# A change to a kernel

A Trainium2 kernel in raw Bass. Each change is traced through the code before it is run; then its result is given, and at the end why.

## The inputs

The reference program's inputs, by name, type and shape:

~~~text
L0_attn_x: float32 [16, 512, 256]
L0_attn_in_w: float32 [1024, 256]
L0_attn_conv_w: float32 [512, 1, 4]
L0_attn_conv_b: float32 [512]
L0_attn_xproj_w: float32 [48, 512]
L0_attn_dt_w: float32 [512, 16]
L0_attn_dt_b: float32 [512]
L0_attn_A_log: float32 [512, 16]
L0_attn_D: float32 [512]
L0_attn_out_w: float32 [256, 512]
L0_ffn_w1_w: float32 [1024, 256]
L0_ffn_w1_s: float32 [1024]
L0_ffn_w2_w: float32 [1024, 256]
L0_ffn_w2_s: float32 [1024]
L0_ffn_h1_w: float32 [1024, 1024]
L0_ffn_h1_s: float32 [1024]
L0_ffn_h2_w: float32 [1024, 1024]
L0_ffn_h2_s: float32 [1024]
L0_ffn_w3_w: float32 [256, 1024]
L0_ffn_w3_s: float32 [256]
~~~

## The kernel

This version passes the check below. Parts that the changes do not touch are left out, as marked.

~~~python
from contextlib import ExitStack
import concourse.bass as bass
from concourse import mybir
F32 = mybir.dt.float32
F32R = mybir.dt.float32r
I32 = mybir.dt.int32
ALU = mybir.AluOpType
ACT = mybir.ActivationFunctionType
P = 128
BATCH, SEQ, DIM = 16, 512, 256
INNER, STATES, RANK, TAPS, HIDDEN = 512, 16, 16, 4, 1024
KD = DIM // P
DC = INNER // P
HC = HIDDEN // P
TT = SEQ // P
TILES = STATES * DC
PAIRS = TILES // 2
DTC = RANK + STATES
EPS = 1e-5
C_CONVB, C_D, C_DTB, C_ALOG = TAPS, TAPS + 1, TAPS + 2, TAPS + 3
CHAN = TAPS + 3 + STATES
L1_SLOTS, W3_SLOTS = HC // 2, 2
SLOTS = L1_SLOTS + 2 * HC + W3_SLOTS
SLOT_COLS = HC * P
ENTRY_COLS = SLOT_COLS // 2
RING = 4
HALVES = 4 * HC
QUARTERS = 2 * W3_SLOTS
T_XT, T_RES, T_OUT, T_ADD, T_STATS, T_NORM, T_X1T = (0, 1), (2, 4, 6, 8), (11, 12, 15, 16), (13, 17), 18, 19, (20, 21)
E_W3, E_SCALE, E_ADD, E_STATS, E_NORM = (11, 12, 13, 14), (13, 15), (14, 16), 17, 18
A_L1 = 22
A_HI, A_LO = 2, 3
HALF_AT = [33, 34, 35, 36, 37, 38, 40, 41, 42, 43, 44, 45, 47, 48, 49, 50,
           54, 55, 56, 57, 58, 59, 61, 62, 63, 64, 65, 66, 68, 69, 70, 71]
GELU_AT = {39: (0, 1, 2), 46: (3, 4, 5), 51: (6, 7), 60: (8, 9, 10), 67: (11, 12, 13), 72: (14, 15)}
HI_AT = {40: (0,), 41: (1,), 42: (2,), 47: (3,), 48: (4,), 49: (5,), 52: (6, 7),
         61: (8,), 62: (9,), 63: (10,), 68: (11,), 69: (12,), 70: (13,), 73: (14, 15)}
LO_AFTER = 1
F_XT, F_XX, F_DBL, F_DBL_OUT, F_BT, F_BT_OUT = (18, 19), (22, 24, 26, 28), 31, 32, 33, 34
F_DT, F_DU = (35, 37, 39, 41), (57, 58, 59, 60)
EXP_LEAD, B_LEAD, SCALE_LEAD = 3, 2, 6
PREP_AT = {2 * k: k for k in range(SLOTS)}
X32 = 4
SPLITS = 4
def build(nc, x, in_wT, chan, xproj_wT, dt_wT, out_wT, ffn_w, ffn_s, w3_s, ident_in, out):
    c_dram = nc.dram_tensor("c_rows", [BATCH, STATES, SEQ], F32, kind="Internal").ap()
    w_dram = nc.dram_tensor("split_weights", [2, SLOTS, P, SLOT_COLS], F32, kind="Internal").ap()
    with ExitStack() as ctx:
        def sb(name, shape, dt=F32):
            return ctx.enter_context(nc.sbuf_tensor(name, shape, dt))
        def sem(name):
            return ctx.enter_context(nc.semaphore(name))
        ident = sb("ident", [P, P])
        inw = sb("inw", [P, KD, 2 * INNER])
        outw = sb("outw", [P, DC, DIM])
        xprojw = sb("xprojw", [P, DC, DTC + STATES])
# ... lines 57 to 74 left out
        delta2 = sb("delta2", [P, 2, DC, SEQ])
        bT2 = sb("bT2", [P, 2, TT, STATES])
        du = sb("du", [P, DC, SEQ])
        duT = sb("duT", [P, TT, INNER])
        c_rows = sb("c_rows_sb", [P, 2, SEQ])
        dB = sb("dB", [P, 2, TT, INNER])
        dA = sb("dA", [P, 4, SEQ])
        hC = sb("hC", [P, 2, 2, SEQ])
        ring = sb("ring", [P, RING, ENTRY_COLS], F32R)
        x1 = sb("x1", [P, TT, DIM])
        ha_hi = sb("ha_hi", [P, HC, SEQ], F32R)
        ha_lo = sb("ha_lo", [P, HC, SEQ], F32R)
        hb_hi = sb("hb_hi", [P, HC, SEQ], F32R)
        hb_lo = sb("hb_lo", [P, HC, SEQ], F32R)
        gate = sb("gate", [P, 2, SEQ])
        x32 = sb("x32", [P, X32, SEQ])
        out_st = sb("out_st", [P, TT, DIM])
        stats = sb("stats", [P, 2, TT, 6])
        stats_seen = sb("stats_seen", [P, 2])
        mv = sb("mv", [P, 2, TT, 2])
        var_eps = sb("var_eps", [P, 2, TT])
        rstd = sb("rstd", [P, 2, TT])
        xdbl = xT[0:DTC, 0, :]
        x1T_hi, x1T_lo = hb_hi[:, 0:KD, :], hb_lo[:, 0:KD, :]
        sp_w = out_st[:].rearrange("p (a t) d -> p a (t d)", a=2)
        raw = x32[:].rearrange("p (s a) l -> p s (a l)", s=2)
        split_hi = ha_hi[:].rearrange("p (s a) l -> p s (a l)", s=SPLITS)
        split_lo = ha_lo[:].rearrange("p (s a) l -> p s (a l)", s=SPLITS)
        scan_ps = ctx.enter_context(nc.psum_tensor("scan_ps", [P, 4, SEQ], F32))
        ffn_ps = [ctx.enter_context(nc.psum_tensor(f"ffn_ps{i}", [P, SEQ], F32)) for i in range(3)]
        misc_ps = ctx.enter_context(nc.psum_tensor("misc_ps", [P, SEQ], F32))
        const_loaded = sem("const_loaded")
        raw_loaded = [sem(f"raw_loaded{i}") for i in range(2)]
        split_stored = [sem(f"split_stored{i}") for i in range(SPLITS)]
        xf_loaded = sem("xf_loaded")
        xr_loaded = sem("xr_loaded")
        c_stored = sem("c_stored")
        c_loaded = [sem(f"c_loaded{i}") for i in range(2)]
        ring_loaded = [sem(f"ring_loaded{i}") for i in range(RING)]
        out_stored = sem("out_stored")
        const_dve, const_exp, const_s12 = sem("const_dve"), sem("const_exp"), sem("const_s12")
# ... lines 116 to 122 left out
        xT_ready, conv_base, conv_taps = sem("xT_ready"), sem("conv_base"), sem("conv_taps")
        u_tanh, u_ready, xdbl_ready, bT_ready = sem("u_tanh"), sem("u_ready"), sem("xdbl_ready"), sem("bT_ready")
        dt_ready, sp_abs, sp_exp, sp_plus = sem("dt_ready"), sem("sp_abs"), sem("sp_exp"), sem("sp_plus")
        sp_lost, sp_ln, sp_max = sem("sp_lost"), sem("sp_ln"), sem("sp_max")
        delta_ready, du_ready, y_init = sem("delta_ready"), sem("du_ready"), sem("y_init")
# ... lines 128 to 131 left out
        y_gated, z_ready = sem("y_gated"), sem("z_ready")
        x1_ready, x1_hi, x1_lo = sem("x1_ready"), sem("x1_hi"), sem("x1_lo")
# ... lines 134 to 137 left out
        l1_tanh, l1_gate, l1_x32 = sem("l1_tanh"), sem("l1_gate"), sem("l1_x32")
# ... lines 139 to 141 left out
        CONST_LOADS, CONST_DVE = 8, 7
        FFN_TILES = 3 * HC
        def wait_past(eng, semaphore, value):
            if not (isinstance(value, int) and value <= 0):
                eng.wait_ge(semaphore, value)
        def rows(i, par):
            def row(k):
                if isinstance(i, int) and not 0 <= i + k < BATCH:
                    return None, None
                return i + k, (par + k) % 2
            return row(0), row(1), row(-1), row(-2)
        def main_loop(eng, iteration, *args):
            iteration(1, 1, *args)
            with eng.Fori(0, (BATCH - 4) // 2) as j:
                for h in range(2):
                    iteration(2 * j + (2 + h), h, *args)
            for i in range(BATCH - 2, BATCH + 2):
                iteration(i, i % 2, *args)
        def ring_entries(parts):
            halves = HC * parts
            w3 = halves + HALVES * parts
            return halves, w3, w3 + (QUARTERS if parts == 1 else TT * QUARTERS * parts)
        @block.sync
        def _(sp):
# ... lines 166 to 169 left out
            def load_front(r):
                wait_past(sp, pe_xT, r * KD)
                sp.dma_start(xf[:], x[r]).then_inc(xf_loaded, 16)
            def load_tail(i):
                wait_past(sp, x1_ready, i * TT)
                sp.dma_start(xt[:], x[i]).then_inc(xr_loaded, 16)
            def store_c(r):
                sp.wait_ge(xdbl_ready, r + 1)
                sp.dma_start(c_dram[r], xdbl[RANK:DTC, :]).then_inc(c_stored, 16)
            def store_parts(k):
                sp.wait_ge(split_lo_done, k + 1)
                for p, part in enumerate((split_hi, split_lo)):
                    sp.dma_start(w_dram[p, k], part[:, k % SPLITS, :].bitcast(F32)
                                 ).then_inc(split_stored[k % SPLITS], 16)
            def load_weights(f, entries, parts):
                first_half, first_w3, total = ring_entries(parts)
                for e in entries:
                    used = e - RING
                    if used < 0:
                        wait_past(sp, pe_w3, f * TT)
                    elif used < first_half:
                        sp.wait_ge(pe_l1, f * (2 * HC) + 2 * (used // parts + 1))
                    elif used < first_w3:
                        sp.wait_ge(pe_half, f * HALVES + ((used - first_half) // parts + 1))
                    else:
                        t, q = divmod((used - first_w3) // parts, QUARTERS)
                        if q == QUARTERS - 1:
                            sp.wait_ge(pe_w3, f * TT + (t + 1))
                        else:
                            sp.wait_ge(pe_quarter, f * (TT * (QUARTERS - 1)) + (t * (QUARTERS - 1) + q + 1))
                    if e < first_half:
                        half, part = divmod(e, parts)
                    elif e < first_w3:
                        half, part = divmod(e - first_half, parts)
                        half += HC
                    else:
                        half, part = divmod((e - first_w3) % (QUARTERS * parts), parts)
                        half += HC + HALVES
                    sp.dma_start(ring[:, e % RING, :].bitcast(F32),
                                 w_dram[part, half // 2][:, (half % 2) * ENTRY_COLS:(half % 2 + 1) * ENTRY_COLS]
                                 ).then_inc(ring_loaded[e % RING], 16)
            load_front(0)
            for k in range(2):
# ... lines 213 to 227 left out
            def iteration(i, par, parts):
                (_, _), (front, _), (tail, _), (end, _) = rows(i, par)
                first_half, first_w3, total = ring_entries(parts)
                if front is not None:
                    load_front(front)
                if end is not None:
                    load_weights(end, range(first_w3, total), parts)
                if tail is not None:
                    load_weights(tail, range(RING), parts)
                if end is not None:
                    sp.wait_ge(out_ready, end * TT + TT)
                    sp.dma_start(out[end], out_st[:]).then_inc(out_stored, 16)
                if tail is not None:
                    if not (isinstance(i, int) and i >= BATCH):
                        load_tail(i)
                    load_weights(tail, range(RING, first_half), parts)
                    mid = first_half + RING
                    load_weights(tail, range(first_half, mid), parts)
                    if front is not None:
                        store_c(front)
                    load_weights(tail, range(mid, first_w3), parts)
            with sp.If(general > 0):
                main_loop(sp, iteration, 2)
            with sp.Else():
                main_loop(sp, iteration, 1)
            sp.wait_ge(out_stored, 16 * BATCH)
            sp.wait_ge(c_stored, 16 * BATCH)
        @block.tensor
        def _(pe):
            pe.wait_ge(const_loaded, 16 * CONST_LOADS)
            pe.wait_ge(const_dve, CONST_DVE)
            def transposes(dst, src, n):
                for j in range(n):
                    mm = nc.tensor.transpose(dst[:, j * P:(j + 1) * P], src(j), ident[:])
                return mm
            def in_proj(col):
                for k in range(KD):
                    mm = nc.tensor.matmul(misc_ps[:], inw[:, k, col * P:(col + 1) * P], xT[:, k, :],
                                          start=(k == 0), stop=(k == KD - 1))
                return mm
            def b_tile(r, s):
                n, c = divmod(s, DC)
                if c == 0:
                    pe.wait_ge(dB_ready, r * (STATES * TT) + (n + 1) * TT)
                wait_past(pe, hC_done, r * PAIRS + ((s - 4) // 2 + 1))
                transposes(scan_ps[:, s % 4], lambda t: dB[:, n % 2, t, c * P:(c + 1) * P], TT
                           ).then_inc(pe_dBu, 1)
            def front_step(i, r, par, s, tail):
                if s in F_XT:
                    k = F_XT.index(s)
                    if k:
                        pe.wait_ge(xT_ready, r * KD + k)
                    else:
                        pe.wait_ge(xf_loaded, r * 16 + 16)
                        if tail is not None:
                            pe.wait_ge(z_ready, tail * 2 + 2)
                        else:
                            wait_past(pe, duT_ready, i * TT + TT)
                    transposes(misc_ps, lambda t: xf[:, t, k * P:(k + 1) * P], TT).then_inc(pe_xT, 1)
                if s in F_XX:
                    c = F_XX.index(s)
                    if c:
                        pe.wait_ge(conv_taps, r * (DC * (TAPS - 1)) + c * (TAPS - 1))
                    else:
                        pe.wait_ge(xT_ready, r * KD + KD)
                        if tail is not None:
                            pe.wait_ge(x1_lo, tail * KD + KD)
                    in_proj(c).then_inc(pe_xx, 1)
                if s == F_DBL:
                    pe.wait_ge(u_ready, r * DC + DC)
                    for c in range(DC):
                        mm = nc.tensor.matmul(misc_ps[0:DTC, :], xprojw[:, c, 0:DTC], y2[:, par, c, :],
                                              start=(c == 0), stop=(c == DC - 1))
                    mm.then_inc(pe_dbl, 1)
                if s == F_BT:
                    pe.wait_ge(xdbl_ready, r + 1)
                    for t in range(TT):
                        for c in range(DC):
                            mm = nc.tensor.matmul(misc_ps[:, t * STATES:(t + 1) * STATES],
                                                  y2[:, par, c, t * P:(t + 1) * P], xprojw[:, c, DTC:],
                                                  start=(c == 0), stop=(c == DC - 1))
                    mm.then_inc(pe_bT, 1)
                if s in F_DT:
                    c = F_DT.index(s)
                    if c:
                        pe.wait_ge(dt_ready, r * DC + c)
                    else:
                        pe.wait_ge(bT_ready, r + 1)
                    nc.tensor.matmul(misc_ps[:], dtw[:, c * P:(c + 1) * P], xdbl[0:RANK, :],
                                     start=True, stop=True).then_inc(pe_dt, 1)
                if s in F_DU:
                    t = F_DU.index(s)
                    if t:
                        pe.wait_ge(duT_ready, r * TT + t)
                    else:
                        pe.wait_ge(du_ready, r * DC + DC)
                    transposes(misc_ps, lambda c: du[:, c, t * P:(t + 1) * P], DC).then_inc(pe_duT, 1)
            def tail_step(r, par, s, front):
                if s in T_XT:
                    k = T_XT.index(s)
                    if k:
                        pe.wait_ge(tail_xT_ready, r * KD + k)
                    elif isinstance(r, int) and r == BATCH - 1:
                        pe.wait_ge(x1_lo, r * KD)
                    else:
                        pe.wait_ge(duT_ready, r * TT + 2 * TT)
                    if not k:
                        pe.wait_ge(xr_loaded, r * 16 + 16)
                    transposes(misc_ps, lambda t: xt[:, t, k * P:(k + 1) * P], TT).then_inc(pe_tail_xT, 1)
                if s in T_RES:
                    c = T_RES.index(s)
                    if c:
                        pe.wait_ge(v_ready, r * DC + c)
                    else:
                        pe.wait_ge(tail_xT_ready, r * KD + KD)
                    in_proj(DC + c).then_inc(pe_res, 1)
                if s in T_OUT:
                    t = T_OUT.index(s)
                    if t == 0:
                        pe.wait_ge(y_gated, r * DC + DC)
                    if t == 2:
                        pe.wait_ge(z_ready, r * 2 + 1)
                    for c in range(DC):
                        mm = nc.tensor.matmul(misc_ps[:, (t % 2) * DIM:(t % 2 + 1) * DIM],
                                              y2[:, par, c, t * P:(t + 1) * P], outw[:, c, :],
                                              start=(c == 0), stop=(c == DC - 1))
                    mm.then_inc(pe_out, 1)
                if s in T_X1T:
                    k = T_X1T.index(s)
                    if k:
                        pe.wait_ge(x1_lo, r * KD + k)
                    else:
                        pe.wait_ge(x1_ready, r * TT + TT)
                        if front is not None:
                            pe.wait_ge(xT_ready, front * KD + KD)
                    transposes(misc_ps, lambda t: x1[:, t, k * P:(k + 1) * P], TT).then_inc(pe_x1T, 1)
            def wait_entry(f, e, parts):
                per_row = ring_entries(parts)[2] // RING
                pe.wait_ge(ring_loaded[e % RING], f * (16 * per_row) + 16 * (e // RING + 1))
            def products(dst, steps, first, last):
                for n, (w, a) in enumerate(steps):
                    mm = nc.tensor.matmul(dst, w, a, start=(first and n == 0), stop=(last and n == len(steps) - 1))
                return mm
            def l1_tile(f, o, parts):
                if o == 0:
                    pe.wait_ge(x1_lo, f * KD + KD)
                for p in range(parts):
                    wait_entry(f, o * parts + p, parts)
                for q in range(2):
                    job = 2 * o + q
                    if job >= 3:
                        prev = job - 3
                        pe.wait_ge(l1_x32 if prev % 2 else l1_gate, f * HC + (prev // 2 + 1))
                    steps = [(ring[:, (o * parts + p) % RING, (q * KD + k) * P:(q * KD + k + 1) * P], a[:, k, :])
                             for p in range(parts) for k in range(KD) for a in (x1T_hi, x1T_lo)]
                    products(ffn_ps[job % 3][:], steps, True, True).then_inc(pe_l1, 1)
            def half_tile(f, m, parts):
# ... lines 385 to 387 left out
                if kh == 0:
# ... lines 389 to 391 left out
                    if prev < 2 * HC:
                        pe.wait_ge(l1_x32 if prev % 2 else l1_gate, f * HC + (prev // 2 + 1))
                    else:
                        pe.wait_ge(gelu_x32, f * (2 * HC) + (prev - 2 * HC + 1))
# ... lines 396 to 403 left out
            def w3_tile(f, t, parts):
# ... lines 405 to 410 left out
                for q in range(QUARTERS):
                    steps = []
                    for p in range(parts):
                        e = first_w3 + (q if parts == 1 else (t * QUARTERS + q) * parts + p)
                        if parts > 1 or t == 0:
                            wait_entry(f, e, parts)
                        steps += [(a[:, 2 * q + k, t * P:(t + 1) * P], ring[:, e % RING, k * DIM:(k + 1) * DIM])
                                  for k in range(2) for a in (ha_hi, ha_lo)]
                    mm = products(ffn_ps[job % 3][:, (t % 2) * DIM:(t % 2 + 1) * DIM], steps, q == 0,
                                  q == QUARTERS - 1)
                    if q == QUARTERS - 1:
                        mm.then_inc(pe_w3, 1)
                    elif parts > 1:
                        mm.then_inc(pe_quarter, 1)
            def iteration(i, par, parts):
                (scan, _), (front, fpar), (tail, tpar), (end, _) = rows(i, par)
                for s in range(TILES):
                    if s + B_LEAD < TILES:
                        if scan is not None:
                            b_tile(scan, s + B_LEAD)
                    elif front is not None:
                        b_tile(front, s + B_LEAD - TILES)
                    if tail is not None:
                        tail_step(tail, tpar, s, front)
                    if front is not None:
                        front_step(i, front, fpar, s, tail)
                    if end is not None:
                        if s + TILES in HALF_AT:
                            half_tile(end, HALF_AT.index(s + TILES), parts)
                        if s in E_W3:
                            w3_tile(end, E_W3.index(s), parts)
                    if tail is not None:
                        if A_L1 <= s < A_L1 + HC:
                            l1_tile(tail, s - A_L1, parts)
                        if s in HALF_AT:
                            half_tile(tail, HALF_AT.index(s), parts)
            iteration(-1, 1, 1)
            iteration(0, 0, 1)
# ... lines 449 to 457 left out
        def _(act):
# ... lines 459 to 461 left out
            def split_slot(k):
                act.wait_ge(raw_loaded[k % 2], 16 * (k // 2 + 1))
                if k >= SPLITS:
                    act.wait_ge(split_stored[k % SPLITS], 32 * (k // SPLITS))
                nc.scalar.activation(split_hi[:, k % SPLITS, :], raw[:, k % 2, :], ACT.Copy).then_inc(split_hi_done, 1)
            def sum_low(k):
                act.wait_ge(split_lo_done, k + 1)
                nc.scalar.activation(raw[:, k % 2, :], split_lo[:, k % SPLITS, :].bitcast(F32), ACT.Abs,
                                     accum_out=low_sums[:, k:k + 1]).then_inc(split_sum_done, 1)
            def load_c(r, n):
                wait_past(act, hC_done, r * PAIRS + 2 * (n - 1))
                act.wait_ge(c_stored, r * 16 + 16)
                act.dma_start(c_rows[:, n % 2], c_dram[r][n].partition_broadcast(P)).then_inc(c_loaded[n % 2], 16)
            def exp_tile(r, par, s):
                n, c = divmod(s, DC)
                if s == 0:
                    act.wait_ge(delta_ready, r * DC + DC)
                wait_past(act, scan_done, r * TILES + (s - 3))
                nc.scalar.activation(dA[:, s % 4], delta2[:, par, c, :], ACT.Exp, scale=a_neg[:, c, n:n + 1]
                                     ).then_inc(dA_ready, 1)
            def scale_tile(r, par, m):
                n, t = divmod(m, TT)
                if n == 0:
                    act.wait_ge(duT_ready, r * TT + (t + 1))
                if t == 0:
                    wait_past(act, pe_dBu, r * TILES + (n - 1) * DC)
                nc.scalar.activation(dB[:, n % 2, t, :], duT[:, t, :], ACT.Copy, scale=bT2[:, par, t, n:n + 1]
                                     ).then_inc(dB_ready, 1)
            def front_step(r, par, s):
                if s in F_XT:
                    k = F_XT.index(s)
                    act.wait_ge(pe_xT, r * KD + (k + 1))
                    nc.scalar.activation(xT[:, k, :], misc_ps[:], ACT.Copy).then_inc(xT_ready, 1)
                if s - 1 in F_XX:
                    c = F_XX.index(s - 1)
                    act.wait_ge(pe_xx, r * DC + (c + 1))
                    nc.scalar.activation(y2[:, par, c, :], misc_ps[:], ACT.Identity, bias=conv_half[:, c, TAPS:],
                                         scale=conv_half[:, c, TAPS - 1:TAPS]).then_inc(conv_base, 1)
                if s - 2 in F_XX:
                    c = F_XX.index(s - 2)
                    act.wait_ge(conv_taps, r * (DC * (TAPS - 1)) + (c + 1) * (TAPS - 1))
                    nc.scalar.activation(delta2[:, par, c, :], y2[:, par, c, :], ACT.Tanh).then_inc(u_tanh, 1)
                if s == F_DBL_OUT:
                    act.wait_ge(pe_dbl, r + 1)
                    wait_past(act, c_stored, r * 16)
                    nc.scalar.activation(xdbl, misc_ps[0:DTC, :], ACT.Copy).then_inc(xdbl_ready, 1)
                if s == F_BT_OUT:
                    act.wait_ge(pe_bT, r + 1)
                    nc.scalar.activation(bT2[:, par], misc_ps[:, 0:TT * STATES].rearrange("p (t n) -> p t n", t=TT),
                                         ACT.Copy).then_inc(bT_ready, 1)
                if s - 2 in F_DT:
                    c = F_DT.index(s - 2)
                    act.wait_ge(dt_ready, r * DC + (c + 1))
                    nc.scalar.activation(du[:, c, :], delta2[:, par, c, :], ACT.Abs).then_inc(sp_abs, 1)
                    act.wait_ge(sp_abs, r * DC + (c + 1))
                    nc.scalar.activation(du[:, c, :], du[:, c, :], ACT.Exp, scale=-1.0).then_inc(sp_exp, 1)
                if s - 4 in F_DT:
                    c = F_DT.index(s - 4)
                    act.wait_ge(sp_lost, r * DC + (c + 1))
                    nc.scalar.activation(sp_w[:, c % 2, :], sp_w[:, c % 2, :], ACT.Ln).then_inc(sp_ln, 1)
                if s in F_DU:
                    t = F_DU.index(s)
                    act.wait_ge(pe_duT, r * TT + (t + 1))
                    wait_past(act, dB_ready, r * (STATES * TT) + (t + 1 - TT))
                    nc.scalar.activation(duT[:, t, :], misc_ps[:], ACT.Copy).then_inc(duT_ready, 1)
            def tail_step(r, s):
                if s in T_XT:
                    k = T_XT.index(s)
                    act.wait_ge(pe_tail_xT, r * KD + (k + 1))
                    nc.scalar.activation(xT[:, k, :], misc_ps[:], ACT.Copy).then_inc(tail_xT_ready, 1)
                if s - 1 in T_RES:
                    c = T_RES.index(s - 1)
                    act.wait_ge(pe_res, r * DC + (c + 1))
                    if c >= 2:
                        act.wait_ge(y_gated, r * DC + (c - 1))
                    nc.scalar.activation(gate[:, c % 2, :], misc_ps[:], ACT.Tanh).then_inc(v_tanh, 1)
                if s in T_X1T:
                    k = T_X1T.index(s)
                    act.wait_ge(pe_x1T, r * KD + (k + 1))
                    nc.scalar.activation(x1T_hi[:, k, :], misc_ps[:], ACT.Copy).then_inc(x1_hi, 1)
            def gelu_tiles(f, tiles):
                for i in tiles:
                    act.wait_ge(pe_half, f * HALVES + 2 * (i + 1))
                    act.wait_ge(ffn_lo, f * FFN_TILES + (HC + i - X32 + 1))
                    nc.scalar.activation(x32[:, i % X32, :], ffn_ps[(2 * HC + i) % 3][:], ACT.Gelu,
                                         scale=fs[:, 2 + i // HC, i % HC:i % HC + 1]).then_inc(gelu_x32, 1)
            def hi_tiles(f, tiles):
                for i in tiles:
                    act.wait_ge(gelu_x32, f * (2 * HC) + (i + 1))
                    if i == HC:
                        act.wait_ge(pe_half, f * HALVES + 2 * HC)
                    dst = hb_hi if i < HC else ha_hi
                    nc.scalar.activation(dst[:, i % HC, :], x32[:, i % X32, :], ACT.Copy).then_inc(ffn_hi, 1)
            def ffn_step(f, s):
                if A_L1 <= s < A_L1 + HC:
                    o = s - A_L1
                    act.wait_ge(pe_l1, f * (2 * HC) + (2 * o + 1))
                    if o >= 2:
                        act.wait_ge(l1_x32, f * HC + (o - 1))
                    nc.scalar.activation(gate[:, o % 2, :], ffn_ps[2 * o % 3][:], ACT.Tanh,
                                         scale=s1_half[:, o:o + 1]).then_inc(l1_tanh, 1)
                if A_L1 + A_HI <= s < A_L1 + A_HI + HC:
                    o = s - A_L1 - A_HI
                    act.wait_ge(l1_x32, f * HC + (o + 1))
                    nc.scalar.activation(ha_hi[:, o, :], x32[:, o % X32, :], ACT.Copy).then_inc(ffn_hi, 1)
                if s in GELU_AT:
                    gelu_tiles(f, GELU_AT[s])
                if s in HI_AT:
                    hi_tiles(f, HI_AT[s])
            def iteration(i, par):
                (scan, spar), (front, fpar), (tail, _), (end, _) = rows(i, par)
                for s in range(TILES):
                    for lead, step in ((EXP_LEAD, exp_tile), (SCALE_LEAD, scale_tile)):
                        if s + lead < TILES:
                            if scan is not None:
                                step(scan, spar, s + lead)
                        elif front is not None:
                            step(front, fpar, s + lead - TILES)
                    if (s + 4) % DC == 0:
                        n = (s + 4) // DC
                        if n < STATES:
                            if scan is not None:
                                load_c(scan, n)
                        elif front is not None:
                            load_c(front, 0)
                    if tail is not None:
                        tail_step(tail, s)
                    if front is not None:
                        front_step(front, fpar, s)
                    if tail is not None:
                        ffn_step(tail, s)
                    if end is not None:
                        ffn_step(end, s + TILES)
                    if isinstance(i, int) and i == 0:
                        if s in PREP_AT:
                            split_slot(PREP_AT[s])
                        if s - 1 in PREP_AT:
                            sum_low(PREP_AT[s - 1])
# ... lines 600 to 603 left out
        def _(dve):
# ... lines 605 to 615 left out
            def split_low(k):
                dve.wait_ge(split_hi_done, k + 1)
                nc.vector.tensor_tensor(split_lo[:, k % SPLITS, :], raw[:, k % 2, :],
                                        split_hi[:, k % SPLITS, :].bitcast(F32), ALU.subtract
                                        ).then_inc(split_lo_done, 1)
            def scan_tile(r, s):
                dve.wait_ge(dA_ready, r * TILES + (s + 1))
                dve.wait_ge(pe_dBu, r * TILES + (s + 1))
                nc.vector.tensor_tensor_scan(scan_ps[:, s % 4], dA[:, s % 4], scan_ps[:, s % 4], 0.0,
                                             ALU.mult, ALU.add).then_inc(scan_done, 1)
            def c_pair(r, p):
                n = p // 2
                if p % 2 == 0:
                    dve.wait_ge(c_loaded[n % 2], r * (16 * STATES // 2) + 16 * (n // 2 + 1))
                wait_past(dve, y_added, r * PAIRS + (p - 1))
                dve.wait_ge(scan_done, r * TILES + (2 * p + 2))
                k = 2 * (p % 2)
                nc.vector.tensor_tensor(hC[:, p % 2], scan_ps[:, k:k + 2],
                                        c_rows[:, n % 2].unsqueeze(1).to_broadcast([P, 2, SEQ]),
                                        ALU.mult).then_inc(hC_done, 1)
            def front_step(r, par, s, end):
                if s - 1 in F_XX:
                    c = F_XX.index(s - 1)
                    for back in range(1, TAPS):
                        if back == 1:
                            dve.wait_ge(conv_base, r * DC + (c + 1))
                        else:
                            dve.wait_ge(conv_taps, r * (DC * (TAPS - 1)) + (c * (TAPS - 1) + back - 1))
                        tap = TAPS - 1 - back
                        nc.vector.scalar_tensor_tensor(
                            out=y2[:, par, c, back:], in0=misc_ps[:, 0:SEQ - back], scalar=conv_half[:, c, tap:tap + 1],
                            in1=y2[:, par, c, back:], op0=ALU.mult, op1=ALU.add).then_inc(conv_taps, 1)
                if s - 2 in F_XX:
                    c = F_XX.index(s - 2)
                    dve.wait_ge(u_tanh, r * DC + (c + 1))
                    nc.vector.scalar_tensor_tensor(out=y2[:, par, c, :], in0=delta2[:, par, c, :], scalar=1.0,
                                                   in1=y2[:, par, c, :], op0=ALU.add, op1=ALU.mult
                                                   ).then_inc(u_ready, 1)
                if s - 1 in F_DT:
                    c = F_DT.index(s - 1)
                    dve.wait_ge(pe_dt, r * DC + (c + 1))
                    nc.vector.tensor_scalar(delta2[:, par, c, :], misc_ps[:], ch[:, c, C_DTB:C_DTB + 1], None,
                                            ALU.add).then_inc(dt_ready, 1)
                if s - 3 in F_DT:
                    c = F_DT.index(s - 3)
                    if c == 0 and end is not None:
                        dve.wait_ge(out_stored, end * 16 + 16)
                    dve.wait_ge(sp_exp, r * DC + (c + 1))
                    if c >= 2:
                        dve.wait_ge(delta_ready, r * DC + (c - 1))
                    nc.vector.tensor_scalar(sp_w[:, c % 2, :], du[:, c, :], 1.0, None, ALU.add).then_inc(sp_plus, 1)
                    dve.wait_ge(sp_plus, r * DC + (c + 1))
                    nc.vector.scalar_tensor_tensor(out=du[:, c, :], in0=sp_w[:, c % 2, :], scalar=1.0, in1=du[:, c, :],
                                                   op0=ALU.subtract, op1=ALU.subtract).then_inc(sp_lost, 1)
                if s - 5 in F_DT:
                    c = F_DT.index(s - 5)
                    dve.wait_ge(sp_lost, r * DC + (c + 1))
                    nc.vector.scalar_tensor_tensor(out=delta2[:, par, c, :], in0=delta2[:, par, c, :], scalar=0.0,
                                                   in1=du[:, c, :], op0=ALU.max, op1=ALU.subtract).then_inc(sp_max, 1)
                    dve.wait_ge(sp_max, r * DC + (c + 1))
                    dve.wait_ge(sp_ln, r * DC + (c + 1))
                    nc.vector.tensor_tensor(delta2[:, par, c, :], delta2[:, par, c, :], sp_w[:, c % 2, :], ALU.add
                                            ).then_inc(delta_ready, 1)
                if s - 7 in F_DT:
                    c = F_DT.index(s - 7)
                    dve.wait_ge(du_ready, r * DC + (c + 1))
                    nc.vector.tensor_scalar(y2[:, par, c, :], y2[:, par, c, :], ch[:, c, C_D:C_D + 1], None,
                                            ALU.mult).then_inc(y_init, 1)
            def statistics(which, src, r, ready):
                for t in range(TT):
                    dve.wait_ge(ready, r * 2 + (t // 2 + 1))
                    nc.vector.bn_stats(stats[:, which, t, :], src[:, t, :]).then_inc(ln_stats[which], 1)
                dve.wait_ge(ln_stats[which], r * TT + TT)
                nc.vector.tensor_copy(stats_seen[:, which:which + 1], stats[:, which, TT - 1, 0:1])
                for t in range(TT):
                    nc.vector.bn_aggr(mv[:, which, t, :], stats[:, which, t, :]).then_inc(ln_aggr[which], 1)
            def normalise(which, src, dst, r, done):
                dve.wait_ge(ln_rstd[which], r + 1)
                for t in range(TT):
                    nc.vector.tensor_scalar(dst[:, t, :], src[:, t, :], mv[:, which, t, 0:1],
                                            rstd[:, which, t:t + 1], ALU.subtract, ALU.mult).then_inc(done, 1)
            def tail_step(r, par, s):
                if s - 1 in T_RES:
                    c = T_RES.index(s - 1)
                    dve.wait_ge(v_tanh, r * DC + (c + 1))
                    nc.vector.scalar_tensor_tensor(out=gate[:, c % 2, :], in0=gate[:, c % 2, :], scalar=1.0,
                                                   in1=misc_ps[:], op0=ALU.add, op1=ALU.mult).then_inc(v_ready, 1)
                if s in T_ADD:
                    k = T_ADD.index(s)
                    dve.wait_ge(pe_out, r * TT + (2 * k + 2))
                    nc.vector.tensor_tensor(xt[:, 2 * k:2 * k + 2, :], misc_ps[:].rearrange("p (t d) -> p t d", t=2),
                                            xt[:, 2 * k:2 * k + 2, :], ALU.add).then_inc(z_ready, 1)
                if s == T_STATS:
                    statistics(0, xt, r, z_ready)
                if s == T_NORM:
                    normalise(0, xt, x1, r, x1_ready)
                if s in T_X1T:
                    k = T_X1T.index(s)
                    dve.wait_ge(x1_hi, r * KD + (k + 1))
                    nc.vector.tensor_tensor(x1T_lo[:, k, :], misc_ps[:], x1T_hi[:, k, :].bitcast(F32), ALU.subtract
                                            ).then_inc(x1_lo, 1)
            def l1_tile(f, o):
                dve.wait_ge(l1_tanh, f * HC + (o + 1))
                nc.vector.scalar_tensor_tensor(out=gate[:, o % 2, :], in0=gate[:, o % 2, :], scalar=1.0,
                                               in1=ffn_ps[2 * o % 3][:], op0=ALU.add, op1=ALU.mult
                                               ).then_inc(l1_gate, 1)
                dve.wait_ge(l1_gate, f * HC + (o + 1))
                dve.wait_ge(pe_l1, f * (2 * HC) + (2 * o + 2))
                if o >= X32:
                    dve.wait_ge(ffn_lo, f * FFN_TILES + (o - X32 + 1))
                nc.vector.scalar_tensor_tensor(out=x32[:, o % X32, :], in0=gate[:, o % 2, :],
                                               scalar=s12_half[:, o:o + 1], in1=ffn_ps[(2 * o + 1) % 3][:],
                                               op0=ALU.mult, op1=ALU.mult).then_inc(l1_x32, 1)
            def end_step(f, s):
                if s in E_SCALE:
                    k = E_SCALE.index(s)
                    dve.wait_ge(pe_w3, f * TT + 2 * (k + 1))
                    nc.vector.tensor_tensor(out_st[:, 2 * k:2 * k + 2, :],
                                            ffn_ps[(4 * HC + k) % 3][:].rearrange("p (t d) -> p t d", t=2),
                                            w3s[:].unsqueeze(1).to_broadcast([P, 2, DIM]), ALU.mult
                                            ).then_inc(w3_scaled, 1)
                if s in E_ADD:
                    k = E_ADD.index(s)
                    dve.wait_ge(w3_scaled, f * 2 + (k + 1))
                    nc.vector.tensor_tensor(out_st[:, 2 * k:2 * k + 2, :], out_st[:, 2 * k:2 * k + 2, :],
                                            x1[:, 2 * k:2 * k + 2, :], ALU.add).then_inc(z2_ready, 1)
                if s == E_STATS:
                    statistics(1, out_st, f, z2_ready)
                if s == E_NORM:
                    normalise(1, out_st, out_st, f, out_ready)
            def iteration(i, par):
                (scan, _), (front, fpar), (tail, tpar), (end, _) = rows(i, par)
                for s in range(TILES):
                    if scan is not None:
                        scan_tile(scan, s)
                        if s % 2:
                            c_pair(scan, s // 2)
                    if end is not None:
                        end_step(end, s)
                    if tail is not None:
                        tail_step(tail, tpar, s)
                    if front is not None:
                        front_step(front, fpar, s, end)
                    if tail is not None and A_L1 <= s < A_L1 + HC:
                        l1_tile(tail, s - A_L1)
                    if isinstance(i, int) and i == 0 and s in PREP_AT:
                        split_low(PREP_AT[s])
            iteration(-1, 1)
            iteration(0, 0)
            dve.wait_ge(split_sum_done, SLOTS)
            nc.vector.tensor_reduce(low_sum[:], low_sums[:], mybir.AxisListType.X, ALU.add).then_inc(low_summed, 1)
            dve.wait_ge(low_total, 1)
            nc.vector.tensor_copy(low_flag[:], ffn_ps[0][0:1, 0:1]).then_inc(flag_ready, 1)
            main_loop(dve, iteration)
        @block.gpsimd
        def _(pool):
            pool.wait_ge(const_dve, CONST_DVE)
            def y_pair(r, par, p):
                pool.wait_ge(hC_done, r * PAIRS + (p + 1))
                if p == 0:
                    pool.wait_ge(y_init, r * DC + DC)
                if p >= 2:
                    pool.wait_ge(y_added, r * PAIRS + (p - 1))
                c = 2 * (p % 2)
                nc.gpsimd.tensor_tensor(y2[:, par, c:c + 2, :], y2[:, par, c:c + 2, :], hC[:, p % 2], ALU.add
                                        ).then_inc(y_added, 1)
            def gate_tile(r, par, c):
                if c == 0:
                    pool.wait_ge(y_added, r * PAIRS + PAIRS)
                pool.wait_ge(v_ready, r * DC + (c + 1))
                nc.gpsimd.tensor_tensor(y2[:, par, c, :], y2[:, par, c, :], gate[:, c % 2, :], ALU.mult
                                        ).then_inc(y_gated, 1)
            def du_tile(r, par, c):
                pool.wait_ge(delta_ready, r * DC + (c + 1))
                nc.gpsimd.tensor_tensor(du[:, c, :], y2[:, par, c, :], delta2[:, par, c, :], ALU.mult
                                        ).then_inc(du_ready, 1)
            def rstd_of(which, r):
                pool.wait_ge(ln_aggr[which], r * TT + TT)
                nc.gpsimd.tensor_tensor(var_eps[:, which], mv[:, which, :, 1], eps[:], ALU.add
                                        ).then_inc(ln_eps[which], 1)
                pool.wait_ge(ln_eps[which], r + 1)
                nc.gpsimd.tensor_tensor(rstd[:, which], var_eps[:, which], minus_half[:], ALU.pow
                                        ).then_inc(ln_rstd[which], 1)
            def low_tile(f, i):
                pool.wait_ge(ffn_hi, f * FFN_TILES + (i + 1))
                hi, lo = (hb_hi, hb_lo) if HC <= i < 2 * HC else (ha_hi, ha_lo)
                nc.gpsimd.tensor_tensor(lo[:, i % HC, :], x32[:, i % X32, :], hi[:, i % HC, :].bitcast(F32),
                                        ALU.subtract).then_inc(ffn_lo, 1)
            def ffn_step(f, s):
                if A_L1 + A_LO <= s < A_L1 + A_LO + HC:
                    low_tile(f, s - A_L1 - A_LO)
                for i in HI_AT.get(s - LO_AFTER, ()):
                    low_tile(f, HC + i)
            def iteration(i, par):
                (scan, spar), (front, fpar), (tail, tpar), (end, _) = rows(i, par)
                for s in range(TILES):
                    if scan is not None and s % 2:
                        y_pair(scan, spar, s // 2)
                    if tail is not None:
                        if s - 2 in T_RES:
                            gate_tile(tail, tpar, T_RES.index(s - 2))
                        if s == T_STATS:
                            rstd_of(0, tail)
                        ffn_step(tail, s)
                    if end is not None:
                        if s == E_STATS:
                            rstd_of(1, end)
                        ffn_step(end, s + TILES)
                    if front is not None and s - 6 in F_DT:
                        du_tile(front, fpar, F_DT.index(s - 6))
            iteration(-1, 1)
            iteration(0, 0)
            main_loop(pool, iteration)
def kernel(L0_attn_x, L0_attn_in_w, L0_attn_conv_w, L0_attn_conv_b, L0_attn_xproj_w, L0_attn_dt_w, L0_attn_dt_b,
           L0_attn_A_log, L0_attn_D, L0_attn_out_w, L0_ffn_w1_w, L0_ffn_w1_s, L0_ffn_w2_w, L0_ffn_w2_s,
           L0_ffn_h1_w, L0_ffn_h1_s, L0_ffn_h2_w, L0_ffn_h2_s, L0_ffn_w3_w, L0_ffn_w3_s):
    import numpy as np
    import concourse.bacc as bacc
    from concourse.bass_utils import run_bass_kernel_spmd
    def ktiles(wT):
        return wT.reshape(-1, P, wT.shape[1]).transpose(1, 0, 2)
    def channels(a):
        return a.reshape(-1, P, a.shape[1]).transpose(1, 0, 2)
    A = np.asarray
# ... lines 840 to 867 left out
    args = [nc.dram_tensor(n, list(a.shape), mybir.dt.from_np(a.dtype), kind="ExternalInput").ap()
            for n, a in arrays.items()]
    out = nc.dram_tensor("out_tok", [BATCH, P, TT, DIM], F32, kind="ExternalOutput").ap()
# ... lines 871 to 874 left out
~~~

## The check

Each version is built for the chip and then run in the instruction-level simulator with its race detector on. The run must end, and the outputs must be finite and agree with the reference within bounds. A version can fail by a data race, a semaphore race, a deadlock, NaN or inf, wrong values, a read of memory that it has not written, or a refusal by the build. The simulator fills memory that was never written with NaN and refuses most reads of bytes that still belong to an earlier tile. The race detector takes semaphore waits and drains, with what follows from them, as order. Queue order serves between TensorE's matmuls and transposes, except in the row-tile case below; on another engine it does not order a compute instruction's write after an earlier compute instruction's read, whatever the distance. It also counts as data races, when nothing orders them, two engines on one PSUM bank and 32-partition quadrant, reads included; two matmuls from different row tiles of one tiling mode into one bank and quadrant; and two Pool instructions in which different Q7 cores both read or both write the same 16 partitions, the cores being counted from each operand's start partition. A wait on an engine's compute instruction covers its earlier compute instructions. Most reads of SBUF or PSUM bytes last written under another tensor's name are refused, padding included.

## Change 1, to the kernel above

~~~diff
--- before.py
+++ after.py
@@ -26,18 +26,19 @@
 RING = 4
 HALVES = 4 * HC
 QUARTERS = 2 * W3_SLOTS
-T_XT, T_RES, T_OUT, T_ADD, T_STATS, T_NORM, T_X1T = (0, 1), (2, 4, 6, 8), (11, 12, 15, 16), (13, 17), 18, 19, (20, 21)
-E_W3, E_SCALE, E_ADD, E_STATS, E_NORM = (11, 12, 13, 14), (13, 15), (14, 16), 17, 18
-A_L1 = 22
+T_XT, T_RES, T_OUT, T_ADD, T_STATS, T_NORM, T_X1T = (0, 1), (1, 3, 5, 7), (10, 11, 13, 14), (12, 15), 16, 17, (18, 19)
+E_W3, E_SCALE, E_ADD, E_STATS, E_NORM = (9, 10, 11, 12), (11, 13), (12, 14), 15, 16
+A_L1 = 20
 A_HI, A_LO = 2, 3
-HALF_AT = [33, 34, 35, 36, 37, 38, 40, 41, 42, 43, 44, 45, 47, 48, 49, 50,
-           54, 55, 56, 57, 58, 59, 61, 62, 63, 64, 65, 66, 68, 69, 70, 71]
-GELU_AT = {39: (0, 1, 2), 46: (3, 4, 5), 51: (6, 7), 60: (8, 9, 10), 67: (11, 12, 13), 72: (14, 15)}
-HI_AT = {40: (0,), 41: (1,), 42: (2,), 47: (3,), 48: (4,), 49: (5,), 52: (6, 7),
-         61: (8,), 62: (9,), 63: (10,), 68: (11,), 69: (12,), 70: (13,), 73: (14, 15)}
+HALF_AT = [31, 32, 33, 34, 35, 36, 38, 39, 40, 41, 42, 43, 45, 46, 47, 48,
+           52, 53, 54, 55, 56, 57, 59, 60, 61, 62, 63, 64, 66, 67, 68, 69]
+GELU_AT = {37: (0, 1, 2), 44: (3, 4, 5), 49: (6, 7), 58: (8, 9, 10), 65: (11, 12, 13), 70: (14, 15)}
+HI_AT = {38: (0,), 39: (1,), 40: (2,), 45: (3,), 46: (4,), 47: (5,), 50: (6, 7),
+         59: (8,), 60: (9,), 61: (10,), 66: (11,), 67: (12,), 68: (13,), 71: (14, 15)}
 LO_AFTER = 1
-F_XT, F_XX, F_DBL, F_DBL_OUT, F_BT, F_BT_OUT = (18, 19), (22, 24, 26, 28), 31, 32, 33, 34
-F_DT, F_DU = (35, 37, 39, 41), (57, 58, 59, 60)
+F_XT, F_XX, F_DBL, F_DBL_OUT, F_BT, F_BT_OUT = (22, 24), (28, 30, 32, 34), 37, 38, 39, 40
+F_DT, F_LN, F_DELTA, F_DELTA_U, F_Y, F_DU = (41, 42, 43, 44), 49, (50, 50, 51, 51), (51, 52, 53, 54), (52, 53, 54, 55), (
+    57, 58, 59, 60)
 EXP_LEAD, B_LEAD, SCALE_LEAD = 3, 2, 6
 PREP_AT = {2 * k: k for k in range(SLOTS)}
 X32 = 4
@@ -96,7 +97,8 @@
         rstd = sb("rstd", [P, 2, TT])
         xdbl = xT[0:DTC, 0, :]
         x1T_hi, x1T_lo = hb_hi[:, 0:KD, :], hb_lo[:, 0:KD, :]
-        sp_w = out_st[:].rearrange("p (a t) d -> p a (t d)", a=2)
+        sp_w = [out_st[:, 2 * c:2 * c + 2, :].rearrange("p t d -> p (t d)") for c in range(2)] + [
+            gate[:, c, :] for c in range(2)]
         raw = x32[:].rearrange("p (s a) l -> p s (a l)", s=2)
         split_hi = ha_hi[:].rearrange("p (s a) l -> p s (a l)", s=SPLITS)
         split_lo = ha_lo[:].rearrange("p (s a) l -> p s (a l)", s=SPLITS)
@@ -241,7 +243,7 @@
                     if not (isinstance(i, int) and i >= BATCH):
                         load_tail(i)
                     load_weights(tail, range(RING, first_half), parts)
-                    mid = first_half + RING
+                    mid = first_half + parts * sum(h < F_DBL_OUT for h in HALF_AT) + RING
                     load_weights(tail, range(first_half, mid), parts)
                     if front is not None:
                         store_c(front)
@@ -280,7 +282,7 @@
                     else:
                         pe.wait_ge(xf_loaded, r * 16 + 16)
                         if tail is not None:
-                            pe.wait_ge(z_ready, tail * 2 + 2)
+                            pe.wait_ge(x1_lo, tail * KD + KD)
                         else:
                             wait_past(pe, duT_ready, i * TT + TT)
                     transposes(misc_ps, lambda t: xf[:, t, k * P:(k + 1) * P], TT).then_inc(pe_xT, 1)
@@ -290,8 +292,6 @@
                         pe.wait_ge(conv_taps, r * (DC * (TAPS - 1)) + c * (TAPS - 1))
                     else:
                         pe.wait_ge(xT_ready, r * KD + KD)
-                        if tail is not None:
-                            pe.wait_ge(x1_lo, tail * KD + KD)
                     in_proj(c).then_inc(pe_xx, 1)
                 if s == F_DBL:
                     pe.wait_ge(u_ready, r * DC + DC)
@@ -322,7 +322,7 @@
                     else:
                         pe.wait_ge(du_ready, r * DC + DC)
                     transposes(misc_ps, lambda c: du[:, c, t * P:(t + 1) * P], DC).then_inc(pe_duT, 1)
-            def tail_step(r, par, s, front):
+            def tail_step(r, par, s):
                 if s in T_XT:
                     k = T_XT.index(s)
                     if k:
@@ -358,8 +358,6 @@
                         pe.wait_ge(x1_lo, r * KD + k)
                     else:
                         pe.wait_ge(x1_ready, r * TT + TT)
-                        if front is not None:
-                            pe.wait_ge(xT_ready, front * KD + KD)
                     transposes(misc_ps, lambda t: x1[:, t, k * P:(k + 1) * P], TT).then_inc(pe_x1T, 1)
             def wait_entry(f, e, parts):
                 per_row = ring_entries(parts)[2] // RING
@@ -431,7 +429,7 @@
                     elif front is not None:
                         b_tile(front, s + B_LEAD - TILES)
                     if tail is not None:
-                        tail_step(tail, tpar, s, front)
+                        tail_step(tail, tpar, s)
                     if front is not None:
                         front_step(i, front, fpar, s, tail)
                     if end is not None:
@@ -515,10 +513,10 @@
                     nc.scalar.activation(du[:, c, :], delta2[:, par, c, :], ACT.Abs).then_inc(sp_abs, 1)
                     act.wait_ge(sp_abs, r * DC + (c + 1))
                     nc.scalar.activation(du[:, c, :], du[:, c, :], ACT.Exp, scale=-1.0).then_inc(sp_exp, 1)
-                if s - 4 in F_DT:
-                    c = F_DT.index(s - 4)
-                    act.wait_ge(sp_lost, r * DC + (c + 1))
-                    nc.scalar.activation(sp_w[:, c % 2, :], sp_w[:, c % 2, :], ACT.Ln).then_inc(sp_ln, 1)
+                if s == F_LN:
+                    for c in range(DC):
+                        act.wait_ge(sp_lost, r * DC + (c + 1))
+                        nc.scalar.activation(sp_w[c], sp_w[c], ACT.Ln).then_inc(sp_ln, 1)
                 if s in F_DU:
                     t = F_DU.index(s)
                     act.wait_ge(pe_duT, r * TT + (t + 1))
@@ -633,7 +631,7 @@
                 nc.vector.tensor_tensor(hC[:, p % 2], scan_ps[:, k:k + 2],
                                         c_rows[:, n % 2].unsqueeze(1).to_broadcast([P, 2, SEQ]),
                                         ALU.mult).then_inc(hC_done, 1)
-            def front_step(r, par, s, end):
+            def front_step(r, par, s, tail, end):
                 if s - 1 in F_XX:
                     c = F_XX.index(s - 1)
                     for back in range(1, TAPS):
@@ -660,24 +658,26 @@
                     c = F_DT.index(s - 3)
                     if c == 0 and end is not None:
                         dve.wait_ge(out_stored, end * 16 + 16)
+                    if c == 2 and tail is not None:
+                        dve.wait_ge(l1_x32, tail * HC + HC)
                     dve.wait_ge(sp_exp, r * DC + (c + 1))
-                    if c >= 2:
-                        dve.wait_ge(delta_ready, r * DC + (c - 1))
-                    nc.vector.tensor_scalar(sp_w[:, c % 2, :], du[:, c, :], 1.0, None, ALU.add).then_inc(sp_plus, 1)
+                    nc.vector.tensor_scalar(sp_w[c], du[:, c, :], 1.0, None, ALU.add).then_inc(sp_plus, 1)
                     dve.wait_ge(sp_plus, r * DC + (c + 1))
-                    nc.vector.scalar_tensor_tensor(out=du[:, c, :], in0=sp_w[:, c % 2, :], scalar=1.0, in1=du[:, c, :],
+                    nc.vector.scalar_tensor_tensor(out=du[:, c, :], in0=sp_w[c], scalar=1.0, in1=du[:, c, :],
                                                    op0=ALU.subtract, op1=ALU.subtract).then_inc(sp_lost, 1)
-                if s - 5 in F_DT:
-                    c = F_DT.index(s - 5)
+                if s - 4 in F_DT:
+                    c = F_DT.index(s - 4)
                     dve.wait_ge(sp_lost, r * DC + (c + 1))
                     nc.vector.scalar_tensor_tensor(out=delta2[:, par, c, :], in0=delta2[:, par, c, :], scalar=0.0,
                                                    in1=du[:, c, :], op0=ALU.max, op1=ALU.subtract).then_inc(sp_max, 1)
-                    dve.wait_ge(sp_max, r * DC + (c + 1))
-                    dve.wait_ge(sp_ln, r * DC + (c + 1))
-                    nc.vector.tensor_tensor(delta2[:, par, c, :], delta2[:, par, c, :], sp_w[:, c % 2, :], ALU.add
-                                            ).then_inc(delta_ready, 1)
-                if s - 7 in F_DT:
-                    c = F_DT.index(s - 7)
+                for c in range(DC):
+                    if F_DELTA[c] == s:
+                        dve.wait_ge(sp_max, r * DC + (c + 1))
+                        dve.wait_ge(sp_ln, r * DC + (c + 1))
+                        nc.vector.tensor_tensor(delta2[:, par, c, :], delta2[:, par, c, :], sp_w[c], ALU.add
+                                                ).then_inc(delta_ready, 1)
+                if s in F_Y:
+                    c = F_Y.index(s)
                     dve.wait_ge(du_ready, r * DC + (c + 1))
                     nc.vector.tensor_scalar(y2[:, par, c, :], y2[:, par, c, :], ch[:, c, C_D:C_D + 1], None,
                                             ALU.mult).then_inc(y_init, 1)
@@ -755,7 +755,7 @@
                     if tail is not None:
                         tail_step(tail, tpar, s)
                     if front is not None:
-                        front_step(front, fpar, s, end)
+                        front_step(front, fpar, s, tail, end)
                     if tail is not None and A_L1 <= s < A_L1 + HC:
                         l1_tile(tail, s - A_L1)
                     if isinstance(i, int) and i == 0 and s in PREP_AT:
@@ -821,8 +821,8 @@
                         if s == E_STATS:
                             rstd_of(1, end)
                         ffn_step(end, s + TILES)
-                    if front is not None and s - 6 in F_DT:
-                        du_tile(front, fpar, F_DT.index(s - 6))
+                    if front is not None and s in F_DELTA_U:
+                        du_tile(front, fpar, F_DELTA_U.index(s))
             iteration(-1, 1)
             iteration(0, 0)
             main_loop(pool, iteration)
~~~

### Trace

1. Hunks in order.
- Schedule constants: the tail, end and FFN tables move about two steps earlier. Front moves later (F_XT 22/24, F_XX 28..34, F_DBL 37, F_DT 41..44). F_LN, F_DELTA, F_DELTA_U and F_Y are new.
- `sp_w`: becomes four tiles, two in `out_st` and two in `gate`.
- SP: `mid` gains `parts * sum(h < F_DBL_OUT ...)`.
- PE F_XT: `z_ready` becomes `x1_lo`. F_XX and T_X1T each lose a wait, and `front` leaves `tail_step`.
- ACT: the four Ln run together at F_LN.
- DVE: a new `l1_x32` wait for c == 2, no `delta_ready` wait, sp_max at F_DT+4, delta at F_DELTA, y_init at F_Y.
- Pool: du at F_DELTA_U.

2. `misc_ps`, one bank, tail part. T_XT k=0 waits `duT_ready` at r*4+8. Iteration i has tail i-1 and front i+1, so this covers row i, the previous iteration's last user. Row 15 waits `x1_lo` 30, the last user when iteration 15 has no front. At s=1 T_XT k=1 and T_RES c=0 share a step; c=0 waits `tail_xT_ready` r*2+2, which is ACT's copy of k=1. T_RES c waits `v_ready`, which follows both the Tanh and the DVE read. T_OUT 10 waits all `y_gated`; t=2 at 13 waits `z_ready` r*2+1 (DVE at 12). T_X1T at 18 waits `x1_ready` (DVE at 17), later than both z adds.

3. Does dropping T_X1T's `xT_ready` wait expose the bank? Formerly F_XT (18, 19) preceded T_X1T (20, 21). Now the order is reversed: F_XT k=0 at 22 waits `x1_lo` tail*2+2, and `x1_lo` follows `x1_hi`, so both readers are done. The wait dropped from F_XX c=0 is inherited by that F_XT, as PE issues it earlier; c=0 still waits `xT_ready` r*2+2. With no tail, `duT_ready` i*4+4 gives 0 at iteration -1 and 4 at iteration 0. The bank stays ordered.

4. Front remainder. F_DBL at 37 waits all `u_ready` (DVE at 30, 32, 34, 36), which follows the taps and the ACT base. F_BT 39 waits `xdbl_ready` (ACT 38); F_DT c=0 at 41 waits `bT_ready` (ACT 40); F_DT c waits `dt_ready` c. F_DU at 57 waits `du_ready` r*4+4, which implies every `dt_ready`. `xT` is overwritten by ACT after `pe_xT`; PE's in_proj reads are earlier matmuls, covered by that wait. `xdbl` overlays `xT`: the next tail copy is after ACT's `load_c(front, 0)` at s=60, which waits `c_stored`.

5. F_DT spacing is now one step. Can PE and DVE deadlock? PE at s=42 first issues b_tile(44), needing `hC_done` pair 20 (DVE 41), then waits `dt_ready` 1, which DVE gives at s=42 after scan tile 42. That tile's transpose was issued at PE s=40. PE at 44 waits `dt_ready` 3, also at DVE 44, and there the `s - 1` branch precedes the `s - 3` branch. ACT's Abs and Exp run at 43..46, DVE's sp_plus at 44..47. No cycle closes.

6. `gate` as sp_w[2], sp_w[3]: do the L1 accesses overlap? L1 runs at 20..27. The DVE write for c=2 is at s=46, after `dve.wait_ge(l1_x32, tail * HC + HC)`, DVE's last read of `gate`; the Tanh writes precede it through `l1_tanh`. c=3 follows in the same queue after that wait. Pool's gate_tile reads end at s=9, and T_OUT waits `y_gated` before the chain to L1.

7. Next use of `gate`: tail Tanh c=0 at s=2 of the following iteration. Its chain is `pe_res`, `tail_xT_ready`, T_XT with `duT_ready`, `pe_duT`, all `du_ready`, all `delta_ready`. The DVE reads of sp_w[2] and sp_w[3] finish first, and ACT's Ln precedes them through `sp_ln`. For iterations -1 and 0 there is no tail: row 1's sp_plus waits `sp_exp`, issued after ACT waited `pe_duT` of row 0, so row 0's reads are past.

8. `out_st` as sp_w[0], sp_w[1]: c=0 at s=44 waits `out_stored` end*16+16; SP issues that store after `out_ready` at s=16. The removed `delta_ready` wait only guarded slot reuse, which four tiles end. Across rows step 7's chain serves. E_SCALE at s=11 writes after DVE has waited `du_ready` at F_Y. The order of the `out_st` accesses in late iterations without a front is unaltered by the diff; any more of end_step's waits lie in lines left out.

9. Softplus data flow. sp_plus writes sp_w[c]; sp_lost waits it and rewrites `du`; Ln at 49 waits `sp_lost` c+1 (DVE 47), so it cannot overwrite sp_w before that read. sp_max at 45..48 waits `sp_lost`. The add at 50, 50, 51, 51 waits `sp_max` and `sp_ln`; the `for c` loop handles the duplicate steps. Pool du at 51..54 waits `delta_ready`, whose queue position follows sp_max's read of `du`. y_init waits `du_ready`. DVE at 53 needs `du_ready` 2 from pool 52, while pool 53 needs hC pair 26 from DVE 53, issued before y_init in that step. This closes.

10. SP order. HALF_AT below 38 is 31..36, six entries, so `mid = first_half + 6*parts + 4`. For parts=2 the last load before store_c is relative entry 15, freeing entry 11, half 5, at PE s=36. store_c waits ACT 38, needing PE 37. ACT's gelu at 37 needs `pe_half` 6, halves 0..5. So nothing ahead of xdbl needs an entry behind store_c; for parts=1 it is entry 9, freeing half 5 likewise. With the old `mid`, half 4 at parts=1 would have lacked its entry; the new sum settles that.

11. FFN and end shifts. Halves, gelu, hi and lo keep their spacing: the last lo is at s=8 and W3 begins at 9. L1 job 0 reuses `ffn_ps[0]` after w3 k=1 (job 33); E_SCALE at 13 precedes `x1_lo` on DVE, which L1 awaits. `x1`: E_ADD reads at 12 and 14, T_NORM writes at 17 after `ln_rstd[0]`, itself after pool's wait on DVE's `ln_aggr[0]` at 16; that covers the reads. E_STATS 15 and T_STATS 16 keep pool's order.

12. Prologue. Row 1's xdbl moves from s=32 to 38 while weight splitting runs through s=43. Where SP puts store_c(1) among the split stores is in lines left out, so this order cannot be checked.

13. Operands: the new sp_w views are [128, 512] SBUF slices from partition 0, legal for ACT and DVE, and each is written by sp_plus before any read. No space is added.

14. The forecast is a pass. The riskiest access is sp_plus writing `gate` at s=46, closed by `dve.wait_ge(l1_x32, tail * HC + HC)` on one side and the `duT_ready` chain on the other. The remaining doubt is the unseen prologue order, where a fault would be a deadlock.

Verdict before the run: it passes the check (chance of passing: 84 in 100).

### Result

The version passed the check.

## Why change 1 passed

A near version deadlocked:

~~~text
DeadlockException: Deadlock detected!
simulate(): machine quiescent with 41 timeline(s) still parked — deadlock:
  core 0 I-11857: parked on SemWait { wait: SyncWait { sync_type: semaphore, id: 112, ant_name: Some("ring_loaded0"), wait_mode: sem_ge_imm, wait_value: Some(64), wait_reg: None }, receive_overhead_ns: 29 }
  core 0 I-
~~~

From that version to this one:

~~~diff
--- before.py
+++ after.py
@@ -244,5 +244,5 @@
                         load_tail(i)
                     load_weights(tail, range(RING, first_half), parts)
-                    mid = first_half + RING
+                    mid = first_half + parts * sum(h < F_DBL_OUT for h in HALF_AT) + RING
                     load_weights(tail, range(first_half, mid), parts)
                     if front is not None:
~~~

The easiest place to break was SP's queue order. `F_DBL_OUT` moved to 38 while `HALF_AT` moved down to 31, so six half tiles (31 to 36) now stand on PE ahead of the xdbl matmul at 37. SP issues in order, so their ring loads must precede `store_c(front)`, which waits `xdbl_ready`. The line `mid = first_half + parts * sum(h < F_DBL_OUT for h in HALF_AT) + RING` ensures that.

In the near version `mid` was `first_half + RING`. With parts = 1 the loads before `store_c` end at entry 11, so halves 0 to 3 have weights. Half 4, at s=35, uses entry 12: slot 0, value 16 * (12 // 4 + 1) = 64 for row 0. The message shows `ring_loaded0` parked at 64, which fits. PE never reaches `F_DBL`, ACT never increments `xdbl_ready`, and SP stays in `store_c`: a cycle. The message is cut, so the other parked members are likely, taken from the code.

The earlier kernel was safe with the short form: its first half was at 33, after `F_DBL_OUT` at 32, so the sum is 0. The rule comes from the code: a load that PE needs before xdbl must not stand behind the store that waits for xdbl.

The trace in hindsight. The forecast was right. Step 10 decided it: it counted six halves below 38, followed the last load to half 5 at s=36 for both values of parts, and named half 4 at parts=1 as the one the old `mid` would starve. The near version's message fits that count. Step 14 ranked the `gate` overlay as riskiest; the run that failed was about step 10's order.

No step's conclusion is false, but the last clause of step 8 is inexact: `end_step` is printed in full, so any further wait that orders its writes to `out_st` in late iterations must stand elsewhere, for example in the left-out lines of `w3_tile`.

Step 12 rested on left-out lines (where SP puts `store_c(1)`) and part of step 8 on waits that it took to be left out. The pass settles the prologue order for the simulator, along with the `gate` and `out_st` overlays, and says nothing about the chip.

To carry over. When a schedule change moves consumers of ring loads ahead of the producer that a store on the same in-order issuing queue waits for, count the loads needed before that producer and check that they are all issued before the store, for each value of parts.
